# A change to a kernel

A Trainium2 kernel in raw Bass. Each change is traced through the code before it is run; then its result is given, and at the end why.

## The inputs

The reference program's inputs, by name, type and shape:

~~~text
L0_attn_hidden_states: float32 [8, 512, 128]
L0_attn_ln1_g: float32 [128]
L0_attn_ln1_b: float32 [128]
L0_attn_ln2_g: float32 [128]
L0_attn_ln2_b: float32 [128]
L0_attn_q_U: float32 [128, 16, 48]
L0_attn_q_V: float32 [16, 48, 8]
L0_attn_q_b: float32 [16, 8]
L0_attn_k_U: float32 [128, 16, 48]
L0_attn_k_V: float32 [16, 48, 8]
L0_attn_k_b: float32 [16, 8]
L0_attn_v_U: float32 [128, 16, 48]
L0_attn_v_V: float32 [16, 48, 8]
L0_attn_v_b: float32 [16, 8]
L0_attn_out_U: float32 [128, 96]
L0_attn_out_V: float32 [96, 128]
L0_attn_out_b: float32 [128]
L0_attn_fc1_U: float32 [128, 64]
L0_attn_fc1_V: float32 [64, 512]
L0_attn_fc1_b: float32 [512]
L0_attn_fc2_U: float32 [512, 64]
L0_attn_fc2_V: float32 [64, 128]
L0_attn_fc2_b: float32 [128]
L0_ffn_norm_weight: float32 [128]
L0_ffn_router_w: float32 [8, 128]
L0_ffn_sw1: float32 [128, 512]
L0_ffn_sb1: float32 [512]
L0_ffn_sw2: float32 [512, 128]
L0_ffn_sb2: float32 [128]
L0_ffn_ew1: float32 [8, 128, 512]
L0_ffn_eb1: float32 [8, 512]
L0_ffn_ew2: float32 [8, 512, 128]
L0_ffn_eb2: float32 [8, 128]
L0_c: float32 [8, 128]
L0_wmod: float32 [128, 768]
~~~

## The kernel

This version passes the check below. Parts that the changes do not touch are left out, as marked.

~~~python
import math
import struct
from contextlib import ExitStack
import concourse.bass as bass
from concourse import mybir
F32 = mybir.dt.float32
BF16 = mybir.dt.bfloat16
U32 = mybir.dt.uint32
I32 = mybir.dt.int32
ALU = mybir.AluOpType
ACT = mybir.ActivationFunctionType
AXIS = mybir.AxisListType
P = 128
B, S, D = 8, 512, 128
NT = S // P
HEADS, DH = 16, 8
RANK, PAIRS = 48, HEADS // 2
# ... lines 18 to 20 left out
E = 8
GROUPS, JH = 4, 4
PRODUCTS = [(0, 0), (0, 1), (0, 2), (1, 0), (1, 1), (2, 0)]
SROWS = DH * len(PRODUCTS)
MROWS = 3
QROWS = SROWS + MROWS
HALF = P // 2
SCALE = float(DH) ** -0.5
LN_EPS, RMS_EPS = 1e-5, 1e-8
MASKED = -1e30
SLOTS = 256
N_TILES = (2 * B * S + E * (SLOTS - 1)) // SLOTS
N_REGION = B * S // SLOTS + 1
SPARE_ROWS = (N_TILES - 2 * B * S // SLOTS) * SLOTS
FILL_ROWS = SPARE_ROWS + E * SLOTS
EW = FF + NF * D + NF
ROW = D + 4
S1_UNITS = [(i, [half, half + 2]) for i in (0, 1) for half in range(2)] + [(i, [j]) for i in (2, 3) for j in range(JH)]
S2_UNITS = [(0, [0, 1]), (0, [2, 3]), (1, [0, 1]), (1, [2, 3]), (2, [0, 1, 2, 3]), (3, [0, 1, 2, 3])]
NS1, NS2 = len(S1_UNITS), len(S2_UNITS)
KT_LEN = [S - P * k for k in range(NT)]
KT_OFF = [JH * sum(KT_LEN[:k]) for k in range(NT)]
# ... lines 43 to 69 left out
def ring_order():
    order = []
    def units(m, *us):
# ... lines 73 to 108 left out
class Carve:
    def __init__(self, flat):
        self.flat, self.at = flat, 0
    def take(self, *shape, dt=F32):
        n = math.prod(shape) * (1 if dt == F32 else 2) // (1 if dt == F32 else 4)
        piece = self.flat[:, self.at:self.at + n]
        self.at += n
        if dt != F32:
            piece = piece.bitcast(dt)
        names = "abcd"[:len(shape)]
        if len(shape) == 1:
            return piece
        return piece.rearrange(f"p ({' '.join(names)}) -> p {' '.join(names)}", **dict(zip(names, shape)))
class Step:
# ... lines 123 to 126 left out
    def first(self, lag):
# ... lines 128 to 130 left out
def wait(eng, sem, value):
    if not isinstance(value, int) or value > 0:
        eng.wait_ge(sem, value)
# ... lines 134 to 137 left out
def wait_apart(eng, sem, value, done):
    value = worked_out(eng, value)
    eng.wait_ge(done, 1)
    wait(eng, sem, value)
def pipeline(eng, body, first, last, loop_from, loop_to, unroll=2, count=B):
    for t in range(first, loop_from):
# ... lines 144 to 155 left out
def adaln_block(nc, a, out):
    ctx = ExitStack()
    with ctx:
        def sb(name, shape, dt=F32, until=ctx):
            return until.enter_context(nc.sbuf_tensor(name, shape, dt))
        def pb(name, shape):
            return ctx.enter_context(nc.psum_tensor(name, shape, F32))
        def sem(name):
            return ctx.enter_context(nc.semaphore(name))
        def dram(name, shape, dt=F32):
            return nc.dram_tensor(name, shape, dt, kind="Internal").ap()
# ... lines 167 to 176 left out
        ident_b = sb("ident_b", [P, P], BF16)
        zeros = sb("zeros", [P, P])
# ... lines 179 to 182 left out
        v_zeroed = sem("v_zeroed")
        slots = sb("slots", [P, 2, B * NT], U32)
        tile_expert = sb("tile_expert", [P, N_TILES], U32)
        tile_row = sb("tile_row", [P, N_TILES], U32)
        front = ctx.enter_context(ExitStack())
        arena = sb("arena", [P, ARENA], until=front)
# ... lines 189 to 195 stand in the diff
        ps_s2 = pb("ps_s2", [P, 4, 512])
        ps_r = pb("ps_r", [P, 3, 512])
        ps_pv = pb("ps_pv", [P, 512])
        ps_m, ps_s1 = ps_r[:, 2, :], ps_r[:, 0:2, :]
        mod_d = dram("mod_d", (B, 6 * D))
# ... lines 201 to 207 stand in the diff
        rec_d = dram("rec_d", (HEADS, S))
        out_tok = out.rearrange("b (i p) d -> p (b i) d", p=P)
        x_tok = a["x"].rearrange("b (i p) d -> p (b i) d", p=P)
        def col(name, k=0):
            return cols[:, COLS[name] + k:COLS[name] + k + 1]
        def attend():
# ... lines 214 to 238 left out
            xn = second.take(2, NT, D)
            after_n = sb("after_n", [P, NT, D], until=front)
            after_t = sb("after_t", [P, S], until=front)
            x_t = second.take(2, S)
            qk_f = second.take(2, S)
            qk_rest = second.take(2, S)
            qk_part = second.take(2, 3, S, dt=BF16)
            row_max = sb("row_max", [P, 2, 2, 2, NT], until=front)
            neg_part = sb("neg_part", [P, MROWS, JH * NT], BF16, until=front)
            neg_left = sb("neg_left", [P, 2, JH * NT], until=front)
            max_rows = sb("max_rows", [MROWS * JH * NT, P], BF16, until=front)
# ... lines 250 to 254 left out
            rec_rows = sb("rec_rows", [P, S], until=front)
            stats = sb("stats", [P, 3, 2, NT, 6], until=front)
            moments = sb("moments", [P, 3, 2, NT, 2], until=front)
# ... lines 258 to 267 stand in the diff
            c_exped, c_steps, silu_ready = sem("c_exped"), sem("c_steps"), sem("silu_ready")
# ... lines 269 to 282 stand in the diff
            s1_done, max_taken = sem("s1_done"), sem("max_taken")
            s2_done, exp_done, pv_done = sem("s2_done"), sem("exp_done"), sem("pv_done")
            ctx_out, ctx_stored, ctx_loaded, sum_loaded = sem("ctx_out"), [sem("ctx_stored0"), sem("ctx_stored1")], sem("ctx_loaded"), sem("sum_loaded")
# ... lines 286 to 292 left out
            SPLIT_OPS, SMALL, EXPS_OF = 5, 11, (2, 4, 5, 6)
            late, early = Carve(arena), Carve(arena_early)
            n3x, n3_t = late.take(2, B * NT, ROW), late.take(B * S)
            gate_b, shared_w1, shared_w2 = early.take(B, D), early.take(FF), early.take(NF, D)
            sb2_all, router_t = early.take(D), early.take(E)
            DENSE = 8
            gate_rows = early.take(B, 3 * D)
            x2_t = early.take(DEEP, S)
            hidden = late.take(NF, S)
            s_hidden = late.take(NF, S)
            gated = late.take(NT, D)
            part = late.take(NT, D)
            h3 = late.take(2, NT, D)
# ... lines 306 to 312 left out
            fill = late.take(FILL_ROWS // P, ROW)
# ... lines 314 to 325 left out
            seen = sb("seen", [P, E], BF16, until=front)
# ... lines 327 to 340 left out
            x_w = [late.take(EW) for k in range(BUF - 1)] + [early.take(EW)]
            bias2 = early.take(BUF, D)
            dead = Carve(arena)
            x_hidden, tok_t = dead.take(BUF, NF, SLOTS), dead.take(BUF, SLOTS)
            biased, res = dead.take(HALVES, D), dead.take(BUF, HALVES, D)
# ... lines 346 to 349 left out
            got = dead.take(B, NT, 2, D)
            dead.at = 2 * B * NT * ROW + B * S + 2 * NF * S + 4 * NT * D
            slot_rows = dead.take(ROWS_DEEP, HALVES, ROW)
# ... lines 353 to 362 left out
            MIX_STEPS = [sum(2 if k in BY_PE else 3 for k in range(b)) for b in range(B + 1)]
# ... lines 364 to 391 left out
            with nc.Block() as block:
                @block.sync
                def _(sp):
                    sp.dma_start(c_t, a["c_t"]).then_inc(c_loaded, 16)
                    sp.dma_start(x_sb[:, 0:NT, :], x_tok[:, 0:NT, :]).then_inc(x_loaded[0], 16)
                    sp.dma_start(w_mod[:, 0:2 * D], a["w_mod"][:, 0:2 * D]).then_inc(w_mod_loaded, 16)
# ... lines 398 to 407 stand in the diff
                    for dst, name in ((out_ut, "out_ut"), (out_v, "out_v"), (fc1_ut, "fc1_ut"), (fc1_v, "fc1_v"),
                                      (fc2_ut, "fc2_ut"), (fc2_v, "fc2_v")):
                        sp.dma_start(dst, a[name]).then_inc(small_loaded, 16)
# ... lines 411 to 415 left out
                    sp.dma_start(mod_sb[:, 2:B, :], mod_d[2:B, 0:2 * D].partition_broadcast(P)).then_inc(mod_spread, 16)
                    def store_stack(b, m):
                        wait(sp, qk_low, 2 * b + m + 1)
# ... lines 419 to 425 stand in the diff
                            sp.dma_start(dst[:, 0:3], part[:, 0:3]).then_inc(stored_q, 16)
                            sp.dma_start(dst[:, 3:5], part[:, 0:2]).then_inc(stored_q, 16)
                            sp.dma_start(dst[:, 5:6], part[:, 0:1]).then_inc(stored_q, 16)
                        else:
                            sp.dma_start(dst[:, 0:3], part[:, 0:1].to_broadcast([P, 3, S])).then_inc(qk_stored, 16)
                            sp.dma_start(dst[:, 3:5], part[:, 1:2].to_broadcast([P, 2, S])).then_inc(qk_stored, 16)
                            sp.dma_start(dst[:, 5:6], part[:, 2:3]).then_inc(qk_stored, 16)
                    def load_stack(b, g, of="qk"):
                        if b == 0:
                            sp.wait_ge(q_stored, 48)
                        if "k" in of:
# ... lines 437 to 451 stand in the diff
                                    .then_inc(st_loaded[g], 16)
                    def store_max(m):
                        wait(sp, act_emptied, BY_ACT["M", m] + 1)
                        for k in range(2):
                            wait(sp, max_loaded[k], 32 * ((m - 1 - k) // 2))
                        sp.dma_start(max_d[m % 2], max_rows[:]).then_inc(max_stored, 16)
                    def load_max(m):
                        b, g = divmod(m, GROUPS)
                        wait(sp, max_stored, 16 * (m + 1))
                        wait(sp, max_loaded[m % 2], 32 * (m // 2))
# ... lines 462 to 468 stand in the diff
                        wait(sp, ctx_loaded, 16 * JH * (b - 1))
                        wait(sp, sum_loaded, 16 * (b - 1))
                        sp.dma_start(ctx_d[b % 2, :, g], ctx_raw[:, p % 2, :]).then_inc(ctx_stored[p % 2], 16)
                    def load_ctx(b):
# ... lines 473 to 475 left out
                        cells = ctx_d[b % 2].rearrange("(j r) g s -> r j g s", j=JH)
                        sp.dma_start(sums[:], cells[DH].rearrange("j g s -> j (g s)").rearrange("j (c s) -> j c s", s=HEADS * S // P)).then_inc(sum_loaded, 16)
                        wait(sp, ctx_ready, b)
                        for j in range(JH):
                            sp.dma_start(ctx_t[DH * GROUPS * j:DH * GROUPS * (j + 1), :], cells[0:DH, j].rearrange("e g s -> g e s"))\
                                .then_inc(ctx_loaded, 16)
                    def move_rec(b):
# ... lines 483 to 487 left out
                        sp.dma_start(rec_rows[:], rec_d.unsqueeze(1).to_broadcast([HEADS, DH, S])).then_inc(rec_loaded, 16)
                    def step(n):
# ... lines 490 to 509 left out
                        if batch_at(n, AFTER_OUT_AT) is not None:
                            b = batch_at(n, AFTER_OUT_AT)
                            sp.wait_ge(act_emptied, BY_ACT["U", b] + 1)
                            wait(sp, after_stored, 16 * b)
                            sp.dma_start(after_d[b], after_t[:]).then_inc(after_stored, 16)
                        if n == EARLY_STEP:
# ... lines 516 to 522 left out
                            for k, at in enumerate((2, 3, 4)):
# ... lines 524 to 560 left out
                    def load_slots(t):
                        k = t % ROWS_DEEP
                        wait(sp, res_ready, HALVES * (t - ROWS_DEEP + 1))
                        row = sp.value_load(tile_row[0:1, t:t + 1], min_val=0, max_val=N_REGION * E + SPARE_ROWS // SLOTS - 1)
                        sp.dma_start(slot_rows[:, k], slots_r[:, bass.ds(row, 1), :, :].rearrange("p a c w -> p (a c) w"))\
# ... lines 566 to 573 left out
                    def store_fill(e):
                        at = sp.value_load(fill_at[0:1, e:e + 1], min_val=N_REGION * SLOTS * e, max_val=N_REGION * SLOTS * e + B * S)
                        chunk = (SPARE_ROWS + SLOTS * e) // P
                        sp.dma_start(slots_d[bass.ds(at, SLOTS), :].rearrange("(c p) w -> p c w", p=P), fill[:, chunk:chunk + SLOTS // P, :])\
# ... lines 578 to 602 left out
                def _(pool):
# ... lines 604 to 613 left out
                    def after_rstd_of(b):
                        rstd_of(2, b, after_moments, after_eps, after_rstd)
                    pool.memset(half_neg[:], -0.5).then_inc(consts, 1)
                    pool.memset(ln_eps[:], LN_EPS).then_inc(consts, 1)
# ... lines 618 to 643 stand in the diff
                    for b in range(NORM_EARLY):
                        x_rstd_of(b)
                        h_rstd_of(b)
                    pool.memset(rms_eps[:], RMS_EPS)
                    pool.memset(per_d[:], 1.0 / D)
                    def qk_remainder(b, m):
                        pool.wait_ge(act_emptied, BY_ACT["QK"[m], b] + 1)
# ... lines 651 to 655 left out
                    def split_max(m):
                        done = SPLIT_OPS * m
                        taken = row_max[:, m % 2].rearrange("p t j i -> p (t j i)")
                        pool.wait_ge(max_taken, NS1 * (m + 1))
                        wait(pool, filled["M"], m)
                        pool.tensor_scalar(neg_part[:, 0], taken, -1.0, None, ALU.mult).then_inc(max_split, 1)
                        pool.wait_ge(max_split, done + 1)
                        pool.tensor_tensor(neg_left[:, 0], taken, neg_part[:, 0], ALU.add).then_inc(max_split, 1)
                        pool.wait_ge(max_split, done + 2)
                        pool.tensor_scalar(neg_part[:, 1], neg_left[:, 0], -1.0, None, ALU.mult).then_inc(max_split, 1)
                        pool.wait_ge(max_split, done + 3)
                        pool.tensor_tensor(neg_left[:, 1], neg_left[:, 0], neg_part[:, 1], ALU.add).then_inc(max_split, 1)
                        pool.wait_ge(max_split, done + 4)
                        pool.tensor_scalar(neg_part[:, 2], neg_left[:, 1], -1.0, None, ALU.mult).then_inc(max_split, 1)
                    def step(n):
# ... lines 671 to 680 left out
                        if batch_at(n, REC_AT) is not None:
                            b_out = batch_at(n, REC_AT)
                            pool.wait_ge(rec_loaded, 16 * (b_out + 1))
                            pool.wait_ge(ctx_loaded, 16 * JH * (b_out + 1))
# ... lines 685 to 695 left out
                        if b is not None:
# ... lines 697 to 700 left out
                            pool.tensor_tensor(hh, hh, fc2_bias[:].unsqueeze(1).to_broadcast([P, NT, D]), ALU.add).then_inc(after_biased, 1)
                        b = batch_at(n, 3)
                        if b is not None:
                            if b == 0:
                                pool.wait_ge(dve_emptied, BY_DVE["B", 0] + 1)
                            pool.wait_ge(xn_ready, NT * (b + 1))
                            hh = h_sb[:, NT * b:NT * (b + 1), :]
                            pool.tensor_tensor(hh, hh, out_bias[:].unsqueeze(1).to_broadcast([P, NT, D]), ALU.add).then_inc(h_biased, 1)
                    for n in range(FIRST_STEP, MERGE):
                        step(n)
                    def table(dst, **pattern):
                        return pool.iota(dst, allow_small_or_imprecise_dtypes=True, **pattern).then_inc(tables, 1)
# ... lines 713 to 739 left out
                    table(first_of[:], pattern=[[-1, E]], base=E, channel_multiplier=0)
                    table(region_at[:], pattern=[[N_REGION * SLOTS, E]], base=0, channel_multiplier=0)
                    table(steps_of[:], pattern=[[SLOTS, B * S // SLOTS]], base=0, channel_multiplier=0)
                    table(tile_no[:], pattern=[[1, N_TILES]], base=0, channel_multiplier=0)
                    pool.wait_ge(tables2, 1)
                    pool.affine_select(out=before_p[:], in_=before_p[:], compare_op=ALU.is_ge, fill=0.0, base=-1,
                                       pattern=[[1, P]], channel_multiplier=-1).then_inc(tables, 1)
                    pool.iota(n3x[:, 0, :, D:D + 1].bitcast(I32).rearrange("p (b n) a -> p b (n a)", n=NT), pattern=[[2 * S, B], [2, NT]], base=0,
                              channel_multiplier=2 * NT).then_inc(tables, 1)
                    pool.iota(n3x[:, 1, :, D:D + 1].bitcast(I32).rearrange("p (b n) a -> p b (n a)", n=NT), pattern=[[2 * S, B], [2, NT]], base=1,
                              channel_multiplier=2 * NT).then_inc(tables, 1)
                    pool.memset(n3x[:, :, :, D + 1:ROW], 0.0).then_inc(tables, 1)
                    pool.memset(fill[:, :, D + 1:ROW], 0.0).then_inc(filled_in, 1)
                    pool.iota(fill[:, :, D:D + 1].bitcast(I32), pattern=[[P, FILL_ROWS // P], [0, 1]], base=2 * B * S,
                              channel_multiplier=1).then_inc(filled_in, 1)
# ... lines 755 to 778 left out
                def _(act):
                    for half in range(2):
                        rows = slice(RANK * half, RANK * half + RANK)
                        act.dma_start(u_t[HALF * half:HALF * half + RANK, 0:2], a["u_t"][rows, 0:2]).then_inc(pairs_loaded, 16)
                        act.dma_start(v_t[HALF * half:HALF * half + RANK], a["v_pairs"][half]).then_inc(pairs_loaded, 16)
                    act.wait_ge(c_loaded, 16)
                    act.activation(c_exp, c_t, ACT.Exp, scale=-1.0).then_inc(c_exped, 1)
                    for half in range(2):
# ... lines 787 to 795 stand in the diff
                                           zeros[:, 0:1].to_broadcast([P, NT * HEADS * 32]), ACT.Copy, bias=1.0).then_inc(v_ones, 1)
                    def exp_unit(n, u):
                        g = n % GROUPS
                        kt, js = S2_UNITS[u]
# ... lines 800 to 802 left out
                        length = KT_LEN[kt]
                        first = KT_OFF[kt] + segment(kt, js[0]) * length
                        dst = probs[:, n % 2, first:first + len(js) * length].rearrange("p (c s) -> p c s", c=2)
                        src = ps_s2[:, 2 * (u % 2):2 * (u % 2) + 2, 0:len(js) * length // 2]
                        act.activation(dst, src, ACT.Exp, scale=SCALE).then_inc(exp_done, 1)
                    def empty_t(b):
# ... lines 809 to 812 left out
                        act.activation(x_t[:, b % 2], ring("T", b), ACT.Identity, bias=col("ln1_b"), scale=col("ln1_g")).then_inc(act_emptied, 1)
                    def empty_qk(b, m):
# ... lines 815 to 820 left out
                        act.activation(qk_part[:, m, 0], ring("QK"[m], b), ACT.Identity, bias=col("qk"[m] + "_b")).then_inc(act_emptied, 1)
                    def qk_middle(b, m):
                        act.wait_ge(qk_rest_ready, 2 * b + m + 1)
                        act.activation(qk_part[:, m, 1], qk_rest[:, m], ACT.Copy).then_inc(qk_mid, 1)
                    def empty_v(b):
                        act.wait_ge(filled["V"], b + 1)
                        wait(act, pv_done, GROUPS * (b - 1))
                        act.activation(v_sb[b % 2][:, :, :, 0:DH].rearrange("p i h e -> p (i h) e"),
                                       ring("V", b).rearrange("p (n e) -> p n e", e=DH), ACT.Copy).then_inc(act_emptied, 1)
                    def empty_max(m):
                        act.wait_ge(filled["M"], m + 1)
                        wait(act, max_stored, 16 * m)
                        act.activation(max_rows[:], ring("M", m)[0:MROWS * JH * NT, 0:P // 2].bitcast(BF16), ACT.Copy).then_inc(act_emptied, 1)
                    def empty_ctx(p):
                        act.wait_ge(pv_done, p + 1)
                        wait(act, ctx_stored[p % 2], 16 * (p // 2))
                        act.activation(ctx_raw[:, p % 2, :], ps_pv[:], ACT.Copy).then_inc(ctx_out, 1)
                    def empty_after(b):
                        act.wait_ge(filled["U"], b + 1)
                        wait(act, after_stored, 16 * b)
                        act.activation(after_t[:], ring("U", b), ACT.Identity, bias=col("ln2_b"), scale=col("ln2_g")).then_inc(act_emptied, 1)
                    def step(n):
                        has = 0 <= n < NG
                        if n == SMALL_STEP:
                            ones_of_v()
                            act.wait_ge(small_done, 1)
                            act.activation(w_out[:], ps_s2[:, 0, 0:D], ACT.Copy).then_inc(small_copied, 1)
                            act.activation(w_fc1[:], ps_s2[:, 2, :], ACT.Copy).then_inc(small_copied, 1)
                            act.activation(w_fc2[:].rearrange("p k d -> p (k d)"), ps_s2[:, 3, :], ACT.Copy).then_inc(small_copied, 1)
# ... lines 850 to 910 left out
                    for n in range(0, B + L1_LAG):
# ... lines 912 to 916 left out
                        if real(n - 2):
                            act.wait_ge(n3t_done, n - 1)
                            act.activation(n3_t[:, S * (n - 2):S * (n - 1)], ps_s1[:, 0, :], ACT.Copy, scale=col("norm_w")).then_inc(n3t_out, 1)
# ... lines 920 to 932 left out
                    for t in range(-1, N_TILES):
                        if real_tile(t + 1):
                            act.wait_ge(turned, t + 2)
                            wait(act, x_l1_done, NF // 2 * (t + 1 - BUF + 1))
                            act.activation(tok_t[:, (t + 1) % BUF], tok_bank(t + 1)[:, 0:SLOTS], ACT.Copy, scale=col("norm_w"))\
# ... lines 938 to 952 left out
                def _(pe):
# ... lines 954 to 956 left out
                    pe.wait_ge(consts2, 1)
                    pe.wait_ge(mod_copied, 1)
                    pe.wait_ge(mod_ready, 1)
                    for b in range(2):
                        pe.matmul(wide_rows(b), ident[0:B, b:b + 1].to_broadcast([B, P]), mod[:, 0:2, :], start=True, stop=True).then_inc(mod_wide, 1)
                    def pairs(*ms):
                        for m in ms:
                            for k in range(PAIRS):
                                for half in range(2):
                                    rows = slice(HALF * half, HALF * half + RANK)
                                    at = DH * (PAIRS * m + k)
                                    mm = pe.matmul(ps_s2[:, half, at:at + DH], u_t[rows, m, k, :], v_t[rows, m, k, :], start=True, stop=True)
# ... lines 969 to 975 stand in the diff
                        if same:
                            before = RING[same[-1]]
                            if before[0] == "S":
                                pe.wait_ge(max_taken, before[1] + 1)
                            elif before in BY_ACT:
                                pe.wait_ge(act_emptied, BY_ACT[before] + 1)
                            else:
                                pe.wait_ge(dve_emptied, BY_DVE[before] + 1)
                        return ring(name, k)
                    def small_weights():
# ... lines 986 to 992 left out
                        for k in range(NF):
                            mm = pe.matmul(ps_s2[:, 3, k * P:(k + 1) * P], fc2_ut[:, k * P:(k + 1) * P], fc2_v, start=True, stop=True)
                        mm.then_inc(small_done, 1)
                    def bias_product():
                        pe.wait_ge(small_copied, 4)
                        pe.matmul(bank("B", 0)[:, 0:D], vb_wide, w_out[:], start=True, stop=True).then_inc(small_done, 1)
                    def transpose_x(b):
                        pe.wait_ge(xn_ready, NT * (b + 1))
                        into = bank("T", b)
                        for i in range(NT):
                            mm = pe.transpose(into[:, i * P:(i + 1) * P], xn[:, b % 2, i, :], ident[:])
                        mm.then_inc(filled["T"], 1)
                    def transpose_after(b):
                        pe.wait_ge(after_ready, NT * (b + 1))
                        into = bank("U", b)
                        for i in range(NT):
                            mm = pe.transpose(into[:, i * P:(i + 1) * P], after_n[:, i, :], ident[:])
                        mm.then_inc(filled["U"], 1)
                    def project(b, m):
                        if b == 0 and m == 0:
                            pe.wait_ge(w_qkv_ready, 4)
                        pe.wait_ge(act_emptied, BY_ACT["T", b] + 1)
                        pe.matmul(bank("QK"[m], b), w_qkv[:, m, :], x_t[:, b % 2], start=True, stop=True).then_inc(filled["QK"[m]], 1)
                    def project_v(b):
                        into = bank("V", b)
                        pe.wait_ge(act_emptied, BY_ACT["T", b] + 1)
                        for i in range(NT):
                            mm = pe.matmul(into[:, i * P:(i + 1) * P], x_t[:, b % 2, i * P:(i + 1) * P], w_qkv[:, 2, :], start=True, stop=True)
                        mm.then_inc(filled["V"], 1)
                    def s1(m, *units):
# ... lines 1023 to 1042 stand in the diff
                                     ident_b[:]).then_inc(filled["M"], 1)
                    def s2(n, u):
                        if not 0 <= n < NG:
                            return
                        b, g = divmod(n, GROUPS)
                        kt, js = S2_UNITS[u]
                        if u == 0:
                            pe.wait_ge(max_loaded[n % 2], 32 * (n // 2 + 1))
                        wait(pe, exp_done, NS2 * n + u - 1)
                        length = KT_LEN[kt]
                        banks = [ps_s2[:, 2 * (u % 2) + half, 0:len(js) // 2 * length].rearrange("p (j s) -> p j s", s=length) for half in range(2)]
                        for stationary, at in ((lower_k, 0), (upper_k, HALF)):
                            for half in range(2):
                                whole = slice(HALF * half, HALF * half + HALF)
                                near = ident_h[whole].unsqueeze(1).to_broadcast([HALF, len(js) // 2, HALF])
                                pe.matmul(banks[half][:, :, at:at + HALF], stationary[whole], near, start=(at == 0), stop=False,
                                          skip_group_check=True)
# ... lines 1060 to 1066 stand in the diff
                            return
                        b, g = divmod(p, GROUPS)
                        pe.wait_ge(exp_done, NS2 * p + EXPS_OF[kt])
                        if kt == 0:
                            wait(pe, ctx_out, p)
                            if g == 0:
                                pe.wait_ge(act_emptied, BY_ACT["V", b] + 1)
                        for j in range(JH):
                            length = KT_LEN[kt]
                            at = KT_OFF[kt] + segment(kt, j) * length
                            mm = pe.matmul(ps_pv[32 * j:32 * j + 32, kt * P:S], v_sb[b % 2][:, kt, GROUPS * j + g, :],
                                           probs[:, p % 2, at:at + length], start=(kt == 0), stop=(kt == NT - 1),
                                           tile_position=(0, 32 * j), skip_group_check=True)
                        if kt == NT - 1:
                            mm.then_inc(pv_done, 1)
                    def project_out(b):
                        pe.wait_ge(ctx_ready, b + 1)
                        into = bank("O", b)
                        for i in range(NT):
                            mm = pe.matmul(into[:, i * P:(i + 1) * P], ctx_n[:, i * P:(i + 1) * P], w_out[:], start=True, stop=True)
                        mm.then_inc(filled["O"], 1)
                    def step(n):
# ... lines 1089 to 1093 left out
                        if m == 0:
                            pe.wait_ge(small_copied, 4)
                            pe.wait_ge(mod_copied, 2)
                            pe.wait_ge(v_ones, 2)
# ... lines 1098 to 1106 left out
                        for kt in range(1, NT):
                            context(n - 1, kt)
# ... lines 1109 to 1134 left out
                    def fc2(b):
# ... lines 1136 to 1138 left out
                        for i in range(NT):
                            for k in range(NF):
                                mm = pe.matmul(ps_pv[:, i * P:(i + 1) * P], hidden[:, k, i * P:(i + 1) * P], w_fc2[:, k, :],
# ... lines 1142 to 1149 left out
                    def l2(b, half):
# ... lines 1151 to 1158 left out
                        for i in (2 * half, 2 * half + 1):
                            for k in range(NF):
                                mm = pe.matmul(into[:, i * P:(i + 1) * P], s_hidden[:, k, i * P:(i + 1) * P], shared_w2[:, k, :],
# ... lines 1162 to 1164 left out
                    def transpose_n3(b):
                        pe.wait_ge(n3_ready, NT * (b + 1))
                        wait(pe, n3t_out, b)
                        for i in range(NT):
                            mm = pe.transpose(ps_s1[:, 0, i * P:(i + 1) * P], n3x[:, 0, NT * b + i, 0:D], ident[:])
                        mm.then_inc(n3t_done, 1)
                    def router(b):
# ... lines 1172 to 1175 left out
                        for i in range(NT):
                            mm = pe.matmul(router_cols[:, i, :], n3_t[:, S * b + i * P:S * b + (i + 1) * P], router_t[:],
# ... lines 1178 to 1190 left out
                    def turn(t):
# ... lines 1192 to 1196 left out
                        for c in range(HALVES):
                            mm = pe.transpose(tok_bank(t)[:, c * P:(c + 1) * P], slot_rows[:, k, c, 0:D], ident[:])
# ... lines 1199 to 1224 left out
                    for t in range(0, N_TILES + 1):
                        if real_tile(t + 1):
                            turn(t + 1)
                        if real_tile(t):
# ... lines 1229 to 1232 left out
                            for f in range(NF):
                                mm = pe.matmul(ps_s2[:, 2 * (k % 2) + f // 2, (f % 2) * SLOTS:(f % 2 + 1) * SLOTS],
# ... lines 1235 to 1237 left out
                        if real_tile(t - 1):
# ... lines 1239 to 1241 left out
                            for c in range(HALVES):
                                for f in range(NF):
                                    mm = pe.matmul(ps_s1[:, k % 2, c * P:(c + 1) * P], x_hidden[:, k, f, c * P:(c + 1) * P],
# ... lines 1245 to 1252 left out
                def _(dve):
# ... lines 1254 to 1405 left out
                    def take_max(m, u):
                        i, js = S1_UNITS[u]
# ... lines 1408 to 1410 left out
                        keys = P * (i + 1)
                        src = ring("S", NS1 * m + u)[:, 0:len(js) * keys].rearrange("p (j s) -> p j s", j=len(js))
# ... lines 1413 to 1440 left out
                    done = iter(range(1, 1000))
# ... lines 1442 to 1491 left out
                    def pick_two(b):
# ... lines 1493 to 1497 left out
                        src = score
                        for c in range(2):
# ... lines 1500 to 1504 left out
                            if c == 0:
                                chain(dve.scalar_tensor_tensor(capped[:], chosen[:, 0], -4.0, score[:], ALU.mult, ALU.add))
                                src = capped
# ... lines 1508 to 1600 left out
                    for b in range(B):
                        done = MIX_STEPS[b]
# ... lines 1603 to 1620 left out
    at = {k[5:]: v for k, v in g.items() if k.startswith("attn_")}
# ... lines 1622 to 1663 left out
~~~

## The check

Each version is built for the chip and then run in the instruction-level simulator with its race detector on. The run must end, and the outputs must be finite and agree with the reference within bounds. A version can fail by a data race, a semaphore race, a deadlock, NaN or inf, wrong values, a read of memory that it has not written, or a refusal by the build. The simulator fills memory that was never written with NaN and refuses most reads of bytes that still belong to an earlier tile.

## Change 1, to the kernel above

~~~diff
--- before.py
+++ after.py
@@ -189,7 +189,8 @@
         arena_early = sb("arena_early", [P, ARENA_EARLY], until=front)
         first, second = Carve(arena), Carve(arena_early)
         work = first.take(2 * PT_LEN)
-        q_st = [first.take(GROUPS, JH, S, dt=BF16) for k in range(2)]
+        q_st = [first.take(GROUPS, 2, S, dt=BF16) for k in range(2)]
+        first.at += GROUPS * 2 * S
         k_st = [first.take(GROUPS, 2, S, dt=BF16) for k in range(2)]
         v_sb = [first.take(NT, HEADS, 32) for k in range(2)]
         mod_sb = second.take(B, 2 * D)
@@ -201,7 +202,7 @@
         slots_d = dram("slots_d", (N_REGION * E * SLOTS + SPARE_ROWS, ROW))
         y_d = dram("y_d", (2 * B * S + FILL_ROWS, D))
         after_d = dram("after_d", (B, P, S))
-        q_d = dram("q_d", (2, len(PRODUCTS) + 1, P, S), BF16)
+        q_d = dram("q_d", (2, len(PRODUCTS), P, S), BF16)
         k_d = dram("k_d", (2, len(PRODUCTS), P, S), BF16)
         max_d = dram("max_d", (2, MROWS * JH * NT, P), BF16)
         ctx_d = dram("ctx_d", (2, P, GROUPS, S))
@@ -258,10 +259,11 @@
             var_eps = sb("var_eps", [P, 3, 2, NT], until=front)
             rstd = sb("rstd", [P, 3, 2, NT], until=front)
             scaled = second.take(NT, D)
-            later_q = sb("later_q", [P, P], BF16, until=front)
             ident_h = sb("ident_h", [P, HALF], BF16, until=front)
-            lower_k = sb("lower_k", [P, P], BF16, until=front)
-            upper_k = sb("upper_k", [P, P], BF16, until=front)
+            later_q = sb("later_q", [P, HALF + P], BF16, until=front)
+            later_k = sb("later_k", [P, HALF + P], BF16, until=front)
+            lower_q, upper_q = later_q[:, HALF:HALF + P], later_q[:, 0:P]
+            lower_k, upper_k = later_k[:, HALF:HALF + P], later_k[:, 0:P]
             probs = work[:].rearrange("p (b n) -> p b n", b=2)
             c_loaded, w_mod_loaded, cols_loaded, pairs_loaded, small_loaded = sem("c_loaded"), sem("w_mod_loaded"), sem("cols_loaded"), sem("pairs_loaded"), sem("small_loaded")
             x_loaded = [sem(f"x_loaded{k}") for k in range(3)]
@@ -269,14 +271,14 @@
             mod_done, mod_copied, mod_steps, mod_ready = sem("mod_done"), sem("mod_copied"), sem("mod_steps"), sem("mod_ready")
             mod_stored, mod_spread, mod_wide = sem("mod_stored"), sem("mod_spread"), sem("mod_wide")
             pairs_done, w_qkv_ready, small_done, small_copied = sem("pairs_done"), sem("w_qkv_ready"), sem("small_done"), sem("small_copied")
-            consts, consts2, k_ones, v_ones, q_zeroed = sem("consts"), sem("consts2"), sem("k_ones"), sem("v_ones"), sem("q_zeroed")
+            consts, consts2, k_ones, v_ones = sem("consts"), sem("consts2"), sem("k_ones"), sem("v_ones")
             x_stats, x_moments, x_eps, x_rstd = sem("x_stats"), sem("x_moments"), sem("x_eps"), sem("x_rstd")
             x_scaled, h_ready, h_stats, h_moments = sem("x_scaled"), sem("h_ready"), sem("h_stats"), sem("h_moments")
             h_eps, h_rstd, xn_ready, h_biased = sem("h_eps"), sem("h_rstd"), sem("xn_ready"), sem("h_biased")
             after_stats, after_moments, after_eps, after_rstd = sem("after_stats"), sem("after_moments"), sem("after_eps"), sem("after_rstd")
             after_ready, after_stored, after_biased = sem("after_ready"), sem("after_stored"), sem("after_biased")
             filled = {u: sem("filled_" + u) for u in ("T", "Q", "K", "V", "M", "O", "U")}
-            act_emptied, dve_emptied, zero_rows = sem("act_emptied"), sem("dve_emptied"), sem("zero_rows")
+            act_emptied, dve_emptied = sem("act_emptied"), sem("dve_emptied")
             qk_rest_ready, qk_mid, qk_low = sem("qk_rest_ready"), sem("qk_mid"), sem("qk_low")
             q_stored, qk_stored, st_loaded = sem("q_stored"), sem("qk_stored"), [sem(f"st_loaded{g}") for g in range(GROUPS)]
             max_split, max_stored, max_loaded = sem("max_split"), sem("max_stored"), [sem("max_loaded0"), sem("max_loaded1")]
@@ -398,10 +400,6 @@
                     sp.dma_start(cols[:], a["cols"]).then_inc(cols_loaded, 16)
                     sp.dma_start(x_sb[:, NT:2 * NT, :], x_tok[:, NT:2 * NT, :]).then_inc(x_loaded[1], 16)
                     sp.dma_start(w_mod[:, 2 * D:6 * D], a["w_mod"][:, 2 * D:6 * D]).then_inc(small_loaded, 16)
-                    sp.wait_ge(v_zeroed, 1)
-                    for k in range(2):
-                        sp.dma_start(q_d[k, len(PRODUCTS)].rearrange("p (c s) -> p c s", c=2),
-                                     zeros[:].bitcast(BF16).unsqueeze(1).to_broadcast([P, 2, S // 2])).then_inc(zero_rows, 16)
                     sp.dma_start(x_sb[:, 2 * NT:3 * NT, :], x_tok[:, 2 * NT:3 * NT, :]).then_inc(x_loaded[1], 16)
                     sp.dma_start(out_b_all, a["out_b"].partition_broadcast(P)).then_inc(small_loaded, 16)
                     sp.dma_start(fc2_bias[:], a["fc2_b"].partition_broadcast(P)).then_inc(small_loaded, 16)
@@ -419,7 +417,7 @@
                         if m == 0 and b >= 2:
                             for g in range(GROUPS):
                                 wait(sp, st_loaded[g], 64 * (b - 1))
-                        dst = (q_d, k_d)[m][b % 2, 0:len(PRODUCTS)].rearrange("k p s -> p k s")
+                        dst = (q_d, k_d)[m][b % 2].rearrange("k p s -> p k s")
                         part = qk_part[:, m]
                         if m == 0:
                             stored_q = q_stored if b == 0 else qk_stored
@@ -437,15 +435,13 @@
                             sp.wait_ge(qk_stored, 16 * (6 * b + 3))
                         if b < 2:
                             wait(sp, k_ones, b + 1)
-                            wait(sp, q_zeroed, b + 1)
-                            wait(sp, zero_rows, 32)
                         wait(sp, s2_done, NS2 * (GROUPS * (b - 2) + g + 1))
                         wait(sp, st_loaded[g], 64 * b)
                         q_rows, k_rows = (src[b % 2].rearrange("k (e h) s -> (k e) h s", h=HEADS) for src in (q_d, k_d))
                         for half in range(2):
                             heads = slice(GROUPS * half + g, HEADS, 2 * GROUPS)
                             if "q" in of:
-                                sp.dma_start(q_st[b % 2][HALF * half:HALF * half + QROWS, g, half:JH:2], q_rows[0:QROWS, heads, :])\
+                                sp.dma_start(q_st[b % 2][HALF * half:HALF * half + SROWS, g], q_rows[0:SROWS, heads, :])\
                                     .then_inc(st_loaded[g], 16)
                             if "k" in of:
                                 sp.dma_start(k_st[b % 2][HALF * half:HALF * half + SROWS, g], k_rows[0:SROWS, heads, :])\
@@ -462,7 +458,7 @@
                         src = max_d[m % 2].rearrange("(m t j i) s -> m t j (i s)", t=2, j=2, i=NT)
                         for half in range(2):
                             row = HALF * half + SROWS
-                            sp.dma_start(q_st[b % 2][row:row + MROWS, g, half:JH:2], src[:, half]).then_inc(max_loaded[m % 2], 16)
+                            sp.dma_start(q_st[b % 2][row:row + MROWS, g], src[:, half]).then_inc(max_loaded[m % 2], 16)
                     def store_ctx(p):
                         b, g = divmod(p, GROUPS)
                         wait(sp, ctx_out, p + 1)
@@ -618,26 +614,21 @@
                     pool.memset(ident[:], 0.0).then_inc(consts, 1)
                     pool.memset(later_q[:], 0.0).then_inc(consts, 1)
                     pool.memset(ident_h[:], 0.0).then_inc(consts, 1)
-                    pool.memset(lower_k[:], 0.0).then_inc(consts, 1)
-                    pool.memset(upper_k[:], 0.0).then_inc(consts, 1)
-                    pool.wait_ge(consts, 7)
+                    pool.memset(later_k[:], 0.0).then_inc(consts, 1)
+                    pool.wait_ge(consts, 6)
                     pool.affine_select(out=ident[:], in_=ident[:], compare_op=ALU.not_equal, fill=1.0, base=0,
                                        pattern=[[-1, P]], channel_multiplier=1).then_inc(consts2, 1)
                     pool.wait_ge(consts2, 1)
                     pool.tensor_copy(ident_b[:], ident[:]).then_inc(consts2, 1)
-                    pool.affine_select(out=later_q[:], in_=later_q[:], compare_op=ALU.is_ge, fill=MASKED, base=0,
-                                       pattern=[[-1, P]], channel_multiplier=1).then_inc(consts2, 1)
                     for half in range(2):
                         rows = slice(HALF * half, HALF * half + HALF)
-                        done = 3 + 3 * half
-                        pool.wait_ge(consts2, done)
                         pool.affine_select(out=ident_h[rows], in_=ident_h[rows], compare_op=ALU.not_equal, fill=1.0, base=0,
                                            pattern=[[-1, HALF]], channel_multiplier=1).then_inc(consts2, 1)
-                        for k, (tensor, base) in enumerate(((lower_k, 0), (upper_k, HALF))):
-                            pool.wait_ge(consts2, done + k + 1)
-                            pool.affine_select(out=tensor[rows], in_=tensor[rows], compare_op=ALU.is_ge, fill=MASKED, base=base,
-                                               pattern=[[-1, P]], channel_multiplier=1).then_inc(consts2, 1)
-                    pool.wait_ge(consts2, 9)
+                        pool.affine_select(out=later_q[rows], in_=later_q[rows], compare_op=ALU.is_ge, fill=MASKED, base=-HALF,
+                                           pattern=[[1, HALF + P]], channel_multiplier=-1).then_inc(consts2, 1)
+                        pool.affine_select(out=later_k[rows], in_=later_k[rows], compare_op=ALU.is_ge, fill=MASKED, base=HALF,
+                                           pattern=[[-1, HALF + P]], channel_multiplier=1).then_inc(consts2, 1)
+                    pool.wait_ge(consts2, 8)
                     one_one = struct.unpack("<f", struct.pack("<I", 0x3F803F80))[0]
                     for stack in k_st:
                         pool.memset(stack[:].bitcast(F32), one_one).then_inc(k_ones, 1)
@@ -787,9 +778,6 @@
                         rows = slice(RANK * half, RANK * half + RANK)
                         act.dma_start(u_t[HALF * half:HALF * half + RANK, 2], a["u_t"][rows, 2]).then_inc(small_loaded, 16)
                     act.wait_ge(v_zeroed, 1)
-                    for stack in q_st:
-                        act.activation(stack[:].rearrange("p g j s -> p (g j s)").bitcast(F32), zeros[:, 0:1].to_broadcast([P, GROUPS * JH * S // 2]), ACT.Copy)\
-                            .then_inc(q_zeroed, 1)
                     def ones_of_v():
                         for v in v_sb:
                             act.activation(v[:].rearrange("p i h e -> p (i h e)"),
@@ -969,7 +957,7 @@
                         mm.then_inc(pairs_done, 1)
                     pe.wait_ge(pairs_loaded, 64)
                     pairs(0, 1)
-                    pe.wait_ge(consts2, 9)
+                    pe.wait_ge(consts2, 8)
                     def bank(name, k):
                         at = PLACE[name, k]
                         same = [k for k in range(at) if RING_BANK[k] == RING_BANK[at]]
@@ -1023,20 +1011,25 @@
                         if not 0 <= m < NG:
                             return
                         b, g = divmod(m, GROUPS)
-                        for u in units:
+                        for u in units[::2]:
                             i, js = S1_UNITS[u]
-                            n = NS1 * m + u
+                            keys = P * (i + 1)
                             if u == 0:
                                 pe.wait_ge(st_loaded[g], 64 * (b + 1))
-                            bnk = bank("S", n)
-                            keys = P * (i + 1)
-                            diag = bnk[:, 0:len(js) * keys].rearrange("p (j s) -> p j s", j=len(js))[:, :, keys - P:keys]
-                            pe.matmul(diag, ident_b[:], later_q[:].unsqueeze(1).to_broadcast([P, len(js), P]), start=True, stop=False,
-                                      skip_group_check=True)
+                            banks = [bank("S", NS1 * m + u + half)[:, 0:len(js) * keys].rearrange("p (j s) -> p j s", s=keys) for half in range(2)]
+                            for stationary, at in ((lower_q, keys - P), (upper_q, keys - HALF)):
+                                for half in range(2):
+                                    whole = slice(HALF * half, HALF * half + HALF)
+                                    near = ident_h[whole].unsqueeze(1).to_broadcast([HALF, len(js), HALF])
+                                    pe.matmul(banks[half][:, :, at:at + HALF], stationary[whole], near, start=(at == keys - P), stop=False,
+                                              skip_group_check=True)
                             for k, j in enumerate(js):
-                                mm = pe.matmul(bnk[:, k * keys:(k + 1) * keys], q_st[b % 2][:, g, j, i * P:(i + 1) * P],
-                                               k_st[b % 2][:, g, j // 2, 0:keys], start=False, stop=True, skip_group_check=True)
-                            mm.then_inc(s1_done, 1)
+                                for half in range(2):
+                                    rows = slice(HALF * half, HALF * half + SROWS)
+                                    mm = pe.matmul(banks[half][:, k, :], q_st[b % 2][rows, g, j // 2, i * P:(i + 1) * P],
+                                                   k_st[b % 2][rows, g, j // 2, 0:keys], start=False, stop=True, skip_group_check=True)
+                                    if k == len(js) - 1:
+                                        mm.then_inc(s1_done, 1)
                     def transpose_max(m):
                         pe.wait_ge(max_split, SPLIT_OPS * (m + 1))
                         pe.transpose(bank("M", m)[0:MROWS * JH * NT, 0:P // 2].bitcast(BF16), neg_part[:].rearrange("p m c -> p (m c)"),
@@ -1060,7 +1053,7 @@
                         for k, j in enumerate(js):
                             rows = slice(HALF * (j % 2), HALF * (j % 2) + QROWS)
                             mm = pe.matmul(banks[j % 2][:, k // 2, :], k_st[b % 2][rows, g, j // 2, kt * P:(kt + 1) * P],
-                                           q_st[b % 2][rows, g, j, kt * P:S], start=False, stop=True, skip_group_check=True)
+                                           q_st[b % 2][rows, g, j // 2, kt * P:S], start=False, stop=True, skip_group_check=True)
                         mm.then_inc(s2_done, 1)
                     def context(p, kt):
                         if not 0 <= p < NG:
~~~

### Trace

1. The hunks in order.
- `q_st` shrinks to `(GROUPS, 2, S)` bf16 per buffer; `first.at` is advanced.
- `q_d` loses its seventh (zero) plane.
- `later_q` and `later_k` become `[P, 192]`; `lower_*` and `upper_*` are column views.
- `q_zeroed` and `zero_rows` are removed, with the zero DMAs, the ACT zero fill and two waits in `load_stack`.
- `store_stack` takes all of `q_d`; `load_stack` writes `SROWS` rows per half; `load_max` writes `q_st[...][row:row + MROWS, g]`.
- Pool constants: `consts` wait 6, `consts2` total 8, waits inside the half loop removed.
- PE waits `consts2` 8; `s1` becomes row-tiled over two banks; `s2` indexes `j // 2`.

2. Arena. Old `q_st`: 2 × (4·4·512·2/4) = 2 × 4096 = 8192 words. New: 2 × 2048 + `GROUPS * 2 * S` = 4096 + 4096 = 8192, so `k_st` and `v_sb` keep their offsets. The SBUF constants go from 3 × 256 B to 2 × 384 B, the same 768 B.

3. Who writes the `q_st` bytes now that the zero fill is gone? `load_stack` writes partitions 0..47 and 64..111, `load_max` 48..50 and 112..114. New `s1` reads `rows` of `SROWS` = 48, after `pe.wait_ge(st_loaded[g], 64 * (b + 1))` (four DMAs of 16). `s2` reads `QROWS` = 51 rows after `max_loaded[n % 2]`. Partitions 51..63 and 115..127 are never read. `k_st` rows 48..50 come from the `one_one` memset. No unwritten row is touched.

4. Head mapping. `heads = slice(4*half + g, 16, 8)` gives two heads. The old slot was `half:JH:2`, so j = half + 2·idx; the new one is partition half `j % 2`, slot `j // 2`. `load_max`: `src[:, half]` is [3, 2, 512], and the destination is [3, 2, 512]. `s2` uses `j % 2` and `j // 2`, which agrees. `k_st` already has this layout.

5. Waits lost with removed blocks. SP loses `v_zeroed`, `q_zeroed`, `zero_rows`. Did the first `q_st` load depend on them against an earlier arena user? The ACT fill itself waited only on `c_loaded` and `v_zeroed`; `load_stack` keeps `k_ones` and `q_stored` 48, which comes later in the data flow. ACT keeps `act.wait_ge(v_zeroed, 1)` for `ones_of_v`. `load_max(m)` still follows `max_stored`, downstream of `max_taken` and `s1_done`; it writes rows 48..50, which `s1` no longer reads.

6. Semaphore counts. `consts`: `half_neg`, `ln_eps`, `ident`, `later_q`, `ident_h`, `later_k` = 6, and the wait is 6, so all memsets are complete before any select. `consts2`: 1 (`ident`) + 1 (`ident_b`) + 2 × 3 = 8. Waiters: 1 on Pool and PE (met only by the first select, since Pool waits on 1 before issuing more), and 8 on Pool and PE, the total. The dropped waits at 3..8 sat between selects; the six new selects touch three tensors × two disjoint partition halves, each in place, and `tensor_copy(ident_b)` touches none of them. No pair overlaps. Waits on `consts2` in the left-out DVE lines cannot be seen.

7. `later_k` values. The old form `base=0, pattern=[[-1, P]], channel_multiplier=1` keeps where p − c ≥ 0; the identity select on `ident_h[rows]` with base 0 for both halves shows p counts from the slice start. New: keep where 64 + p − c' ≥ 0. `lower_k` is c' = 64 + c: p − c ≥ 0, the old base 0. `upper_k` is c' = c: 64 + p − c ≥ 0, the old base `HALF`. Identical.

8. `later_q` values. Old `s1`: out[q, k] = `later_q`[q, k], kept where q ≥ k. New: stationary is `lower_q[whole]`, moving is the identity, so out[q, col] = stationary[col, q]. Keep where −64 + c' − p ≥ 0. `lower_q`: c' = 64 + q, keep q ≥ col, for columns `keys - P` onward. `upper_q`: c' = q, keep q ≥ col + 64, for columns `keys - HALF` onward. The causal mask is reproduced.

9. Unit pairing. `S1_UNITS`: u0 (0,[0,2]), u1 (0,[1,3]), u2 (1,[0,2]), u3 (1,[1,3]), u4..7 (2,[0])..(2,[3]), u8..11 (3,[0])..(3,[3]). With `units[::2]` on even starts: u=0 gives `j // 2` = 0, 1; bank half 0 holds heads j=0,2 and half 1 holds j=1,3, as u0 and u1 expect. u=6: js=[2], slot 1, j=2 and 3. u=10: the same with keys 512, one full bank. u=2: 2 × 256 = 512 columns. The calls of `s1` are left out and do not appear in the diff; the loop is right only if each call passes consecutive pairs beginning on an even unit. `s1_done` gets two increments per pair, half 0 then half 1; the Trainium skill, "TensorE: Matmul & The Clock Gate", states that matmuls complete in program order, so count n+1 still means unit n is done.

10. Written bits. The Trainium skill, "PSUM — Partial Sum Buffer", states that a first matmul clears the bits of the whole bank on the quadrants it writes. Each bank gets one `start=True` (`at == keys - P`) on 128 partitions; `upper_q` overwrites clear columns; the score matmuls add on the diagonal 128 columns and overwrite elsewhere. For i=0, at = 0 and 64, so `start` is set once per bank. All `len(js) * keys` columns that `take_max` reads are written.

11. Banks. The same page warns that two row tiles may not write one bank together. Half 0 writes only `banks[0]`, half 1 only `banks[1]`. Are the banks of units n and n+1 distinct? `ring_order`, `RING_BANK` and `ring` are left out. Across pairs a bank may change row tile, but `bank()` first waits for the previous user's emptying, which orders the writes.

12. Can the earlier wait deadlock? `bank("S", n + 1)` is now called before any matmul of unit n, so PE waits for the previous user of that bank before `s1_done` reaches n+1. With `before[0] == "S"` the wait is `max_taken >= before[1] + 1`. If the ring over the three `ps_r` banks rotates, `before` is older than n, already filled, and DVE reaches it in order. A cycle needs either `before` = unit n itself, or a non-S ring entry placed between n and n+1, or an emptier that ACT or DVE issues after `take_max(n)`. The deciding lines (43 to 108, the step functions) are left out; the printed lines show no cycle.

13. Operands. Stationary `[64, 128]` bf16 starting at column 64 (byte 128), moving broadcast `[64, len(js), 64]`, both starting at partition 0 or 64; score matmuls use 48 rows from the same start partition for `q_st` and `k_st`, moving size at most 512. All start on tile boundaries.

14. Weighing. Counts, masks, layouts and written rows all close on printed lines. The open point is the pairing with the unseen ring order, which could give a deadlock or wrong values. The riskiest new access is the two row tiles writing `banks[half]`, closed by the waits in `bank()`. The forecast is a pass.

Verdict before the run: it passes the check (chance of passing: 72 in 100).

### Result

The version failed with a data race.

~~~text
RaceCondition: Serialization hazard (Pool instruction with Q7 core 4 reading SBUF partitions 64-79 then Pool instruction with Q7 core 0 reading SBUF partitions 64-79): the earlier instruction is Pool instruction #13 and engine Pool is only synchronized with Pool instructions through #12 when the current instruction issues; two Q7 cores both reading, or both writing, the same 16 SBUF partitions at the same time can corrupt data and hang the Pool engine (seen on trn2 hardware). Make the Pool engine wait for the earlier instruction's completion before it issues the current one.
Earlier instruction:
I-2478 :  PL TensorCopy wait:S[consts2]>=1 out=[dt.bfloat16@ident_b_set:[[128, 128], [1, 128]]] in=[dt.float32@ident_set:[[128, 128], [1, 128]]]  update:S[consts2]++1
Current instruction:
I-2488 :  PL TensorScalarAffineSelect out=[dt.bfloat16@ident_h_set+4096:[[64, 64], [1, 64]]] in=[R[Pool_val_1065353216_2489], dt.bfloat16@ident_h_set+4096:[[64, 64], [1, 64]]] base=0 pattern=[[-1, 64]] channel_multiplier=1 compare_op=AluOpType.not_equal fill_value=nan  update:S[consts2]++1
~~~

## Trying a fix

The message names a core hazard, not overlapping operands. Earlier instruction #13, I-2478, copies `ident` to `ident_b` over 128 partitions, so core 4 serves 64-79. Current I-2488 is the `ident_h[rows]` select at half 1: offset 4096 is 64 rows of 64. Cores count from the operand's start partition, so core 0 serves 64-79 there. Pool has waited only on `consts2` 1, the `ident` select, hence "through #12". The change removed the waits from 3 upward, the first of which had also covered the copy. The repair must wait for the copy's completion. Count 2 before the loop does this. The six half selects use cores 0-3 on equal or disjoint partitions, and need no waits between them.

~~~diff
--- before.py
+++ after.py
@@ -621,4 +621,5 @@
                     pool.wait_ge(consts2, 1)
                     pool.tensor_copy(ident_b[:], ident[:]).then_inc(consts2, 1)
+                    pool.wait_ge(consts2, 2)
                     for half in range(2):
                         rows = slice(HALF * half, HALF * half + HALF)
~~~

At the new wait only the `ident` select and the copy have raised `consts2`, so count 2 means both are complete, and all six half selects issue after it. The total stays 8, so the later waits still hold, and no storage changes. Remaining risk lies in what the stop hid: the unit pairs and bank order of `s1`, and left-out waiters on `consts2`. The printed lines favour a pass. Chance of passing: 86 in 100.

The patched version passed the check.

The run confirms that one wait on the copy removes the reported hazard and that the six selects need no waits between them in the simulator; the patched version was not run on a chip. The patch cures the fault and keeps the whole change. It gives up the overlap of the copy with the half 0 selects. A wait for count 5 before the first select of half 1 is another place, not run.

## Why change 1 failed

The rule that decides the case is about cores: two Q7 cores must not both read, or both write, the same 16 SBUF partitions at once, whatever the tensors. It comes from the message. In the kernel before the change, `pool.wait_ge(consts2, done)` with `done` = 6 stood before this select.

The Trainium skill, "GPSIMD Engine Reference", states that consecutive Pool instructions are no barrier between cores. Whether the two meet on a chip depends on timing.

The trace in hindsight. Step 6 went wrong: "the six new selects touch three tensors × two disjoint partition halves, each in place, and `tensor_copy(ident_b)` touches none of them. No pair overlaps." Its counts (6, 8, dropped waits 3..8) are right. It assumed that Pool instructions conflict only through shared bytes, and never compared the partition range of the copy with that of the selects, or their cores.

The printed code showed a 128-partition copy followed, with no wait above 1, by selects on `rows` starting at partition 64. The removed waits deserved a second look: they stood before every select of the loop, although these worked on different tensors and halves. Most of them proved unnecessary in the simulator, but among them was the only cover for the copy.

Step 14 then named the pairing with the unseen ring order as the open point and the row tiles in `banks[half]` as the riskiest new access. The patched version keeps that `s1`, so the open points of steps 9, 11 and 12 gave no failure in the simulator; this settles nothing for the chip.

To carry over. When a change removes waits between Pool instructions in raw Bass, compare their partition ranges and start partitions, not only their tensors. Where two Pool compute instructions would have different cores read, or different cores write, the same 16 SBUF partitions, the later one needs a wait that covers the completion of the earlier one, or an explicit Pool drain between the two, whichever of the two has the higher start partition and even when they touch different tensors. A select starting at partition 64 after a copy over 128 partitions is one such pair.
